# A change to a kernel

A Trainium2 kernel in raw Bass. Each change is traced through the code before it is run; then its result is given, and at the end why.

## The kernel

This version passes the check below. Parts that the changes do not touch are left out, as marked.

~~~python
import concourse.bass as bass
from concourse import mybir
from collections import namedtuple
from contextlib import ExitStack
F32 = mybir.dt.float32
F32R = mybir.dt.float32r
I32 = mybir.dt.int32
ALU = mybir.AluOpType
ACT = mybir.ActivationFunctionType
AX = mybir.AxisListType
P = 128
B = 16
N = 256
T = 16
L = 256
# ... lines 16 to 34 left out
    at = 0
# ... lines 36 to 48 left out
    def of(self, pair):
        return self.early[pair] if pair < len(self.early) else self.sem
    def at(self, pair, name):
        before = pair - len(self.early) if pair >= len(self.early) else 0
        return before * len(self.names) + self.names.index(name) + 1
    def mark(self, pair, name):
        turn = self.turns.get(pair, 0)
        assert self.names[turn] == name, (name, self.names[turn])
        self.turns[pair] = turn + 1
        return self.of(pair), 1
# ... lines 59 to 139 left out
        orders = [[n for q, n in out if q == p and n in CHAINS[c]] for p in range(PAIRS)]
# ... lines 141 to 152 left out
GROUPS = [f"{b}{lc}" for b in range(2) for lc in range(2)]
NO_TILE = ["xg", "rd", "Eexp", "rv0", "rv1", "nrm", "nrm2", "at0", "at1", "exp", "silu"] + ["V" + g for g in GROUPS] + CHAINS["tail"] + CHAINS["ffn"] + [n for c in ONCE for n in CHAINS[c]] + "lg r1 r2 r3 r4 cb".split()
RING = 4
def banks_of(name):
# ... lines 157 to 163 stand in the diff
        def sb(name, shape, dt=F32):
            return ctx.enter_context(nc.sbuf_tensor(name, shape, dt))
        def sem(name):
            return ctx.enter_context(nc.semaphore(name))
        with ExitStack() as loading:
            raw = loading.enter_context(nc.sbuf_tensor("raw_weights", [P, 2 * 768 + 4 * FF + CHUNKS * N], F32))[:, :]
        wqkv_l = sb("wqkv_l", [P, 2, 768], F32R)
        gate_l = sb("gate_l", [P, 2, FF], F32R)
        up_l = sb("up_l", [P, 2, FF], F32R)
        down_l = sb("down_l", [P, CHUNKS, N], F32R)
# ... lines 174 to 185 stand in the diff
        carrier = sb("carrier", [1, 6])
        iw1 = sb("iw1", [T, 18])
        wqkv_h = sb("wqkv_h", [P, 2, 768], F32R)
        wo_s = sb("wo_s", [P, 2, N])
        router = sb("router", [P, 2, 2, 16], F32R)
# ... lines 191 to 197 stand in the diff
        sl = sb("sl", [P, 512])[:, :]
        hb = sb("hb", [P, 512])[:, :]
        def small_at(name, rows=P):
            a, b = SMALL[name]
            return sm[0:rows, a:b]
        def const_at(name, rows=P):
            a, b = CONST[name]
            return cs[0:rows, a:b]
        ident = const_at("ident")
        def views(whole):
            place = [0]
            def part(*shape):
# ... lines 210 to 219 left out
        def conv_room(first, filters, x_f, little, rows):
            part = views(first)
            xT = part(2, 2, N)
# ... lines 223 to 228 left out
            te, eT, eq = (part(2 * T)[0:T].rearrange("p (b s) -> p b s", b=2) for i in range(3))
# ... lines 230 to 233 left out
            emax, esum = part(2)[0:T], part(2)[0:T]
            part = views(rows)
            return Room(
# ... lines 237 to 239 left out
                y_s=[v.rearrange("p (m c k s) -> p m c k s", m=2, c=2, k=3) for v in (y_f, first[:, 1024:2560])],
# ... lines 241 to 290 left out
        bank = [ctx.enter_context(nc.psum_tensor(f"ring{i}", [P, 512], F32)) for i in range(RING)]
# ... lines 292 to 295 left out
        def tile(p, name):
            return bank[PLACE[p, name] % RING]
        def x1_at(p):
            return kept[:, p % 3]
# ... lines 300 to 305 left out
        load = {n: sem("load_" + n) for n in ("first", "small", "rest", "graph", "blocks")}
# ... lines 307 to 315 left out
        out_stored = [sem(f"out_stored{i}") for i in range(3)]
        prep_dve = sem("prep_dve")
        prep_act = sem("prep_act")
        prep_pool = sem("prep_pool")
# ... lines 320 to 323 left out
        def filled_at(p, name):
            sig = filled[chain_of(name)]
            return sig.of(p), sig.at(p, name)
        def fill(p, name):
# ... lines 328 to 334 stand in the diff
            "p2": "th0 th1", "sp0": "ex00 ex01", "sp1": "ex10 ex11", "rv0": "ns00 ns01", "rv1": "ns10 ns11",
            "o0": "sg0", "o1": "sg1", "tc0": "relu0", "tc1": "relu1"}), early("conv_by_act"))
        conv_pool = Signal(sem("conv_by_pool"), ["rstd"], early("conv_by_pool"))
        conv_pe = Signal(sem("conv_by_pe"), in_order("conv", {"o0": "o00 o01"}), early("conv_by_pe"))
# ... lines 339 to 344 left out
        attn_dve = Signal(sem("attn_by_dve"), in_order("attn", {
            "tok0": norm_names["0"], "tok1": norm_names["1"], "nrm": "shift", "xl0": "lo0", "xl1": "lo1", "k0": "kmin0 k0",
# ... lines 347 to 371 left out
        READ_OUT = {"gn": [(conv_dve, "gm")], "M": [(conv_dve, "um")], "prod": [(conv_dve, "te")],
                    "Epre": [(conv_dve, "esub")], "Erep": [(conv_dve, "WE")], "lr": [(conv_act, "r21")],
                    "kt": [(attn_act, "kt")], "kv": [(attn_dve, "kvm")], "dent": [(attn_dve, "da")]}
        for b in BI:
            READ_OUT["xT" + b] = [(conv_act, "xT" + b)]
            READ_OUT["p2_" + b] = [(conv_dve, "pb" + b)]
            READ_OUT["sp" + b] = [(conv_act, f"ex{b}1")]
            READ_OUT["st" + b] = [(conv_dve, f"A{b}2")]
            READ_OUT["o" + b] = [(conv_act, "sg" + b)]
            READ_OUT["tc" + b] = [(conv_act, "relu" + b)]
            READ_OUT["tok" + b] = [(attn_act, f"nm{2 * int(b) + 1}")]
            READ_OUT["tk" + b] = [(route_act, f"nm{2 * int(b) + 1}")]
            READ_OUT["xl" + b] = [(attn_dve, "lo" + b)]
            READ_OUT["xn" + b] = [(route_dve, "lo" + b)]
            READ_OUT["q" + b] = [(attn_dve, "q" + b)]
            READ_OUT["k" + b] = [(attn_dve, "k" + b)]
# ... lines 388 to 394 stand in the diff
        def wait_fill(eng, i):
            turn, name = FILLS[i]
            for signal, result in READ_OUT[name]:
# ... lines 398 to 431 left out
        for half in (1, 0):
            feed_forward(gateT, gate_h, gate_l, 2 * wide, 0, half)
        EARLY_PIECES = len(PIECES)
        for half in (1, 0):
            feed_forward(gateT, gate_h, gate_l, 2 * wide, 1, half)
            for k in range(2):
                feed_forward(upT, up_h, up_l, 6 * wide, k, half)
        for k in (2, 3, 0, 1):
            third = slice(3 * k, 3 * k + 3)
            PIECES.append((down[3 * k * P:(3 * k + 3) * P, :].rearrange("(c j) n -> j c n", j=P), down_h[:, third, :], down_l[:, third, :],
                           raw[:, wide * (10 + k):wide * (11 + k)].rearrange("p (c n) -> p c n", c=3)))
# ... lines 443 to 449 stand in the diff
        def _(sp):
            for b in range(2):
                sp.dma_start(rooms[0].x_s[:, b], x_v[0, b]).then_inc(early_x_loaded[0], 16)
            sp.dma_start(cs[:, 0:256], consts[:, 0:256]).then_inc(load["first"], 16)
            sp.dma_start(sm[:, :], small).then_inc(load["small"], 16)
            sp.dma_start(cs[:, 256:], consts[:, 256:]).then_inc(load["rest"], 16)
            for b in range(2):
                sp.dma_start(rooms[1].x_s[:, b], x_v[1, b]).then_inc(early_x_loaded[1], 16)
# ... lines 458 to 464 stand in the diff
            for k in range(3):
                sp.dma_start(cheb_s[:, k], cheb[k].rearrange("(c m) n -> m c n", m=P)).then_inc(load["graph"], 16)
            sp.dma_start(wo_s[:, :, :], woT.rearrange("(c j) k -> j c k", j=P)).then_inc(load["graph"], 16)
            for i in range(len(PIECES)):
                if i == EARLY_PIECES:
                    sp.wait_ge(tail_dve.of(1), tail_dve.at(1, "n30"))
                    sp.wait_ge(tail_pool.of(1), tail_pool.at(1, "n31"))
                sp.dma_start(PIECES[i][3], PIECES[i][0]).then_inc(piece_loaded[i], 16)
            def prefetch(p):
                sp.wait_ge(tail_pool.of(p - 1), tail_pool.at(p - 1, "xb1"))
                for b in range(2):
                    sp.dma_start(rooms[ROOMS - 1].x_s[:, b], x_v[p, b]).then_inc(x_loaded, 16)
            def store(p, b):
                done = second_half if b else ffn_dve
                sp.wait_ge(done.of(p), done.at(p, f"out{b}"))
                sp.dma_start(out_v[p, b], x1_at(p)[:, :, b, :]).then_inc(out_stored[p % 3], 16)
            def keep_rows(p):
                sp.wait_ge(route_act.of(p), route_act.at(p, "cb"))
                sp.dma_start(rows_kept[p % 2], comb[:, :]).then_inc(rows_written, 16)
                sp.wait_ge(rows_written, 16 * (p + 1))
            def spread_denominators(p):
                sp.wait_ge(attn_dve.of(p), attn_dve.at(p, "dr"))
                by_head = dens_kept[p % 2]
                sp.dma_start(by_head.rearrange("h (q l) -> q h l", l=P), rdh).then_inc(dens_written, 16)
                sp.wait_ge(dens_written, 16 * (p + 1))
                for c in range(2):
                    sp.dma_start(rd_s[:, c, :], by_head[8 * c:8 * c + 8].unsqueeze(1).to_broadcast([8, 16, 512])).then_inc(dens_spread, 16)
            def spread_rows(p, r):
                j = ROUTED_STEPS[r]
                if p or r > 1:
                    user = (p, ROUTED_STEPS[r - 2]) if r > 1 else (p - 1, ROUTED_STEPS[r - 2])
                    sp.wait_ge(ffn_dve.of(user[0]), ffn_dve.at(user[0], f"w{user[1]}"))
                first = 2 * chunks_of(j)[0]
                toks = slice(j // HALF * L, (j // HALF + 1) * L)
                for e in range(2):
                    source = rows_kept[p % 2].rearrange("(c e) l -> e c l", e=2)[e, first // 2:first // 2 + 2, toks]
                    sp.dma_start(over[64 * e:64 * e + 64, r % 2].rearrange("p (c l) -> p c l", c=2),
                                 source.unsqueeze(0).to_broadcast([64, 2, L])).then_inc(over_loaded[r % 2], 16)
# ... lines 503 to 515 left out
            for i in range(3):
                sp.wait_ge(out_stored[i], 32 * len(range(i, PAIRS, 3)))
        @block.gpsimd
        def _(pool):
            pool.memset(minus_half[:, :], -0.5).then_inc(prep_pool, 1)
# ... lines 521 to 527 stand in the diff
            pool.memset(etake[:, :, :], FILLER).then_inc(prep_pool, 1)
            pool.memset(v_s[:, :, :, :, :], 0.0).then_inc(prep_pool, 1)
            pool.wait_ge(prep_pool, 1)
            def front(p, name):
                g = room(p)
                if name == "gn":
                    pool.wait_ge(conv_dve.of(p), conv_dve.at(p, "gvar"))
                    pool.tensor_tensor(g.grstd[:, :], g.gvar[:, :], minus_half[:, 0:4], ALU.pow).then_inc(*conv_pool.mark(p, "rstd"))
                if name == "xb":
                    if p == 0:
                        pool.wait_ge(load["small"], 16)
                    pool.wait_ge(conv_dve.of(p), conv_dve.at(p, "xg3"))
                    beta = small_at("beta").unsqueeze(1).to_broadcast([P, 2, T]).unsqueeze(2).to_broadcast([P, 2, T, T])
                    for b in range(2):
                        pool.wait_ge(*filled_at(p, f"o{b}"))
                        pool.tensor_tensor(g.xb[b].rearrange("p (m f t) -> p m f t", m=2, t=T), g.x_s[:, b].rearrange("p m (f t) -> p m f t", t=T),
                                           beta, ALU.add).then_inc(*tail_pool.mark(p, f"xb{b}"))
                if name == "z1":
                    gm = small_at("gamma").unsqueeze(1).to_broadcast([P, 2, T]).unsqueeze(2).to_broadcast([P, 2, T, T])
                    for b in range(2):
                        pool.wait_ge(tail_dve.of(p), tail_dve.at(p, f"sub{b}"))
                        pool.wait_ge(tail_act.of(p), tail_act.at(p, f"sq{b}"))
                        pool.tensor_tensor(rows_of(p, b), rows_of(p, b), gm, ALU.mult).then_inc(*tail_pool.mark(p, f"zg{b}"))
                if name == "z3":
                    pool.wait_ge(tail_dve.of(p), tail_dve.at(p, f"y{NEWTON - 1}"))
                    pool.wait_ge(tail_pool.of(p), tail_pool.at(p, "zg1"))
                    pool.tensor_tensor(rows_of(p, 1), rows_of(p, 1), per_row(g.vrstd[:, 1]), ALU.mult).then_inc(*tail_pool.mark(p, "n11"))
                    pool.wait_ge(tail_pool.of(p), tail_pool.at(p, "n11"))
                    pool.wait_ge(tail_pool.of(p), tail_pool.at(p, "xb1"))
                    pool.tensor_tensor(rows_of(p, 1), rows_of(p, 1), g.xb[1].rearrange("p (m o t) -> p m o t", m=2, t=T), ALU.add).then_inc(*tail_pool.mark(p, "n31"))
# ... lines 558 to 563 left out
            def ffn(p, kind, j):
                if kind == "w":
                    pool.wait_ge(ffn_act.of(p), ffn_act.at(p, f"hi{j}"))
                    pool.tensor_tensor(hl[:, j % 2, :], hb, hh[:, j % 2, :].bitcast(F32), ALU.subtract).then_inc(*ffn_pool.mark(p, f"lo{j}"))
            run((pool, front, lambda p, name: None, ffn))
        @block.scalar
        def _(act):
            act.wait_ge(load["small"], 16)
            act.activation(router[:, :, 0, :], small_at("router").rearrange("p (k e) -> p k e", k=2), ACT.Copy).then_inc(prep_act, 1)
            def split(i):
                act.wait_ge(piece_loaded[i], 16)
                act.activation(PIECES[i][1], PIECES[i][3], ACT.Copy).then_inc(piece_high, 1)
            def heads(ps, c):
                return ps.rearrange("p (lc j e) -> p (lc j) e", lc=2, e=32)[:, :, 16 * c:16 * c + 16]
            def front(p, name):
                if name in CHAINS["high"]:
                    split(int(name[4:]))
                    return
# ... lines 582 to 595 stand in the diff
                if name in ("Y0", "Y1"):
                    b = int(name[1])
                    if b == 0 and p >= ROOMS:
# ... lines 599 to 606 stand in the diff
                if name == "Epre":
                    act.wait_ge(conv_dve.of(p), conv_dve.at(p, "esub"))
                    act.activation(g.eT[:, :, :], g.eT[:, :, :], ACT.Tanh, scale=0.125).then_inc(*conv_act.mark(p, "expE"))
                if name == "lr":
                    act.activation(g.l2, t[:, 0:N], ACT.Copy).then_inc(*conv_act.mark(p, "l2"))
                    for b in range(2):
                        act.activation(g.r2[64 * b:64 * b + T, :], t[64 * b + 32:64 * b + 32 + T, 0:N], ACT.Copy).then_inc(*conv_act.mark(p, f"r2{b}"))
                if name == "p2":
                    for b in range(2):
                        act.wait_ge(conv_dve.of(p), conv_dve.at(p, f"pb{b}"))
                        act.activation(g.th[:, b], g.th[:, b], ACT.Tanh, scale=0.5).then_inc(*conv_act.mark(p, f"th{b}"))
                if name in ("sp0", "sp1"):
                    b = int(name[2])
                    act.wait_ge(conv_dve.of(p), conv_dve.at(p, f"smax{b}"))
                    for kc in range(2):
                        act.activation(g.sT[:, b, kc, :], t[:, kc * N:(kc + 1) * N], ACT.Exp, bias=g.smax[:, b, kc:kc + 1],
                                       accum_out=g.ssum[:, b, kc:kc + 1]).then_inc(*conv_act.mark(p, f"ex{b}{kc}"))
                if name in ("rv0", "rv1"):
                    b = int(name[2])
                    act.wait_ge(conv_dve.of(p), conv_dve.at(p, f"rinv{b}"))
                    for kc in range(2):
                        act.activation(g.sT[:, b, kc, :], g.sT[:, b, kc, :], ACT.Copy, scale=g.rinv[:, b, kc:kc + 1]).then_inc(*conv_act.mark(p, f"ns{b}{kc}"))
                if name in ("o0", "o1"):
                    b = int(name[1])
# ... lines 631 to 638 stand in the diff
                if name == "silu":
                    act.activation(carrier[:, 4 + p % 2:5 + p % 2], carrier[:, 1:2], ACT.Silu)
                if name == "z1":
                    for b in range(2):
                        act.wait_ge(tail_dve.of(p), tail_dve.at(p, f"sub{b}"))
                        act.activation(g.zsq[:, b].rearrange("p (m r) -> p m r", m=2), x1_at(p)[:, :, b, :], ACT.Square).then_inc(*tail_act.mark(p, f"sq{b}"))
                if name in ("nrm", "nrm2"):
                    sig, own_sig, tiles = (attn_dve, attn_act, ["tok0", "tok1"]) if name == "nrm" else (route_dve, route_act, ["tk0", "tk1"])
                    act.wait_ge(sig.of(p), sig.at(p, "shift"))
                    for q in range(4):
                        act.activation(xt[:, q // 2, q % 2, :], tile(p, tiles[q // 2])[:, (q % 2) * N:(q % 2 + 1) * N], ACT.Identity,
                                       bias=shift[:, q:q + 1], scale=trs[:, q:q + 1]).then_inc(*own_sig.mark(p, f"nm{q}"))
                if name in ("xl0", "xl1"):
                    c = int(name[2])
                    act.activation(normed_h[p % 2][:, c, :], t[:, :], ACT.Copy).then_inc(*attn_act.mark(p, f"hi{c}"))
# ... lines 654 to 657 left out
                if name == "q1":
                    for c in range(2):
                        act.wait_ge(attn_dve.of(p), attn_dve.at(p, f"q{c}"))
                        act.activation(q_eo[:, 0, c, :], q_f[:, c, :], ACT.Copy, scale=const_at("even")).then_inc(*attn_act.mark(p, f"qe{c}"))
                        act.activation(q_eo[:, 1, c, :], q_f[:, c, :], ACT.Copy, scale=const_at("odd")).then_inc(*attn_act.mark(p, f"qo{c}"))
                if name in ("v0", "v1"):
                    b = int(name[1])
                    act.activation(v_s[:, b].rearrange("p c j e -> p (c j) e")[:, :, 0:16], heads(t[:, :], 0), ACT.Copy).then_inc(*attn_act.mark(p, f"ve{b}"))
                    act.activation(v_s[:, b].rearrange("p c j e -> p (c j) e")[:, :, 32:48], heads(t[:, :], 1), ACT.Copy).then_inc(*attn_act.mark(p, f"vo{b}"))
                if name == "kt":
                    act.activation(ktok[:, :], t[:, :], ACT.Copy).then_inc(*attn_act.mark(p, "kt"))
                if name in ("xn0", "xn1"):
                    c = int(name[2])
                    act.activation(normed_h[p % 2][:, c, :], t[:, :], ACT.Copy).then_inc(*route_act.mark(p, f"hi{c}"))
            def route(p, name):
# ... lines 673 to 678 left out
                if name == "cb":
                    if p:
                        act.wait_ge(rows_written, 16 * p)
                    act.activation(comb[:, :], t[0:EXPERTS, :], ACT.Copy).then_inc(*route_act.mark(p, "cb"))
            def ffn(p, kind, j):
# ... lines 684 to 688 left out
                if kind == "w":
                    act.wait_ge(ffn_dve.of(p), ffn_dve.at(p, f"w{j}" if routed(j) else f"h{j}"))
                    act.activation(hh[:, j % 2, :], hb, ACT.Copy).then_inc(*ffn_act.mark(p, f"hi{j}"))
            run((act, front, route, ffn))
        @block.vector
        def _(dve):
            def prepare():
                dve.wait_ge(load["small"], 16)
                dve.wait_ge(load["first"], 16)
                dve.tensor_scalar(ve_h[:, :, :], small_at("ve", T).unsqueeze(1).to_broadcast([T, 4, T]), 0.5, None, ALU.mult).then_inc(prep_dve, 1)
                dve.tensor_copy(iw1[:, 0:16], const_at("ident", T)[:, 0:16]).then_inc(prep_dve, 1)
                dve.tensor_copy(iw1[:, 16:17], small_at("w1", T)).then_inc(prep_dve, 1)
# ... lines 701 to 708 stand in the diff
                dve.tensor_tensor(low, whole, high.bitcast(F32), ALU.subtract).then_inc(piece_low, 1)
            def layer_stats(p, sig, t, b):
                for lc in range(2):
                    q = 2 * b + lc
                    dve.bn_stats(tst[:, q, :], t[:, lc * N:(lc + 1) * N]).then_inc(*sig.mark(p, f"bs{q}"))
            def gather_stats(p, sig):
# ... lines 715 to 719 left out
                dve.tensor_scalar(tve[:, :], tmv[:, :, 1], 1e-5, None, ALU.add).then_inc(*sig.mark(p, "ve"))
            def norm_shift(p, sig, pool_sig):
                dve.wait_ge(pool_sig.of(p), pool_sig.at(p, "rstd"))
                dve.scalar_tensor_tensor(shift[:, :], tmv[:, :, 0], -1.0, trs[:, :], ALU.mult, ALU.mult).then_inc(*sig.mark(p, "shift"))
            def own(sig, p, name):
                dve.wait_ge(sig.of(p), sig.at(p, name))
            def front(p, name):
# ... lines 727 to 732 left out
                if name in ("M", "prod", "Epre", "Erep", "sp0", "sp1", "tok0", "tok1", "xl0", "xl1",
                            "k0", "k1", "q0", "q1", "kv", "dent", "wo0", "wo1", "tk0", "tk1", "xn0", "xn1"):
                    dve.wait_ge(*filled_at(p, name))
# ... lines 736 to 766 left out
                    dve.tensor_reduce(g.ab[:, 0, 0:T], g.um.rearrange("p (s f) -> p s f", f=T), AX.X, ALU.add).then_inc(*cv.mark(p, "sums"))
# ... lines 768 to 770 left out
                if name == "prod":
                    dve.tensor_tensor(g.te[:, :, :], t[0:T, 0:32].rearrange("p (b s) -> p b s", b=2),
                                      small_at("be", T).unsqueeze(1).to_broadcast([T, 2, T]), ALU.add).then_inc(*cv.mark(p, "te"))
                if name == "Epre":
                    e = t[0:T, 0:32].rearrange("p (b s) -> p b s", b=2)
                    dve.tensor_reduce(g.emax[:, :], e, AX.X, ALU.max).then_inc(*cv.mark(p, "emax"))
                    own(cv, p, "emax")
                    dve.tensor_tensor(g.eT[:, :, :], e, g.emax[:, :].unsqueeze(2).to_broadcast([T, 2, T]), ALU.subtract).then_inc(*cv.mark(p, "esub"))
                if name == "Eexp":
                    dve.wait_ge(conv_act.of(p), conv_act.at(p, "expE"))
                    dve.tensor_scalar(g.eq[:, :, :], g.eT[:, :, :], -1.0, 1.0, ALU.mult, ALU.add).then_inc(*cv.mark(p, "e1"))
                    own(cv, p, "e1")
                    dve.reciprocal(g.eq[:, :, :], g.eq[:, :, :]).then_inc(*cv.mark(p, "e2"))
                    own(cv, p, "e2")
                    dve.scalar_tensor_tensor(g.eT[:, :, :], g.eT[:, :, :], 1.0, g.eq[:, :, :], ALU.add, ALU.mult).then_inc(*cv.mark(p, "e3"))
                    own(cv, p, "e3")
                    dve.tensor_tensor(g.eT[:, :, :], g.eT[:, :, :], g.eT[:, :, :], ALU.mult).then_inc(*cv.mark(p, "e4"))
                    own(cv, p, "e4")
                    dve.tensor_tensor(g.eT[:, :, :], g.eT[:, :, :], g.eT[:, :, :], ALU.mult).then_inc(*cv.mark(p, "e5"))
                    own(cv, p, "e5")
                    dve.tensor_reduce(g.esum[:, :], g.eT[:, :, :], AX.X, ALU.add).then_inc(*cv.mark(p, "esum"))
                    own(cv, p, "esum")
                    dve.reciprocal(g.emax[:, :], g.esum[:, :]).then_inc(*cv.mark(p, "erec"))
                    own(cv, p, "erec")
                    dve.tensor_tensor(g.eTx, g.eT[:, :, :].unsqueeze(3).to_broadcast([T, 2, T, T]),
                                      g.emax[:, :].unsqueeze(2).to_broadcast([T, 2, T]).unsqueeze(3).to_broadcast([T, 2, T, T]), ALU.mult).then_inc(*cv.mark(p, "ET"))
                if name == "Erep":
                    if p == 0:
                        dve.wait_ge(prep_pool, PREP_POOL)
                    e = t[:, 0:128].rearrange("p (q s) -> p q s", q=4)
                    dve.tensor_scalar(g.ab[:, :, 32:48], e[:, :, 0:16], small_at("w3"), None, ALU.mult).then_inc(*cv.mark(p, "EW"))
# ... lines 802 to 810 stand in the diff
                    dve.wait_ge(*filled_at(p, name))
# ... lines 812 to 817 stand in the diff
                if name in ("rv0", "rv1"):
                    b = int(name[2])
                    dve.wait_ge(conv_act.of(p), conv_act.at(p, f"ex{b}1"))
                    dve.reciprocal(g.rinv[:, b, :], g.ssum[:, b, :]).then_inc(*cv.mark(p, f"rinv{b}"))
                if name in ("st0", "st1"):
                    b = int(name[2])
                    dve.wait_ge(*filled_at(p, name))
# ... lines 825 to 827 left out
                    for k in range(3):
                        if b and k < 2:
                            dve.wait_ge(conv_pe.of(p), conv_pe.at(p, f"o0{k}"))
                        if b and k == 2:
                            dve.wait_ge(*filled_at(p, "o0"))
                        dve.tensor_tensor(g.a_s[:, k].rearrange("p c n -> p (c n)"), t[:, :], cheb_s[:, k].rearrange("p c n -> p (c n)"), ALU.mult).then_inc(*cv.mark(p, f"A{b}{k}"))
                if name == "z1":
                    for b in range(2):
                        dve.wait_ge(conv_act.of(p), conv_act.at(p, f"relu{b}"))
                        dve.tensor_reduce(g.msum[:, b].rearrange("p (m o) -> p m o", m=2), rows_of(p, b), AX.X, ALU.add).then_inc(*tl.mark(p, f"sum{b}"))
                    for b in range(2):
                        own(tl, p, f"sum{b}")
                        dve.scalar_tensor_tensor(rows_of(p, b), per_row(g.msum[:, b]), -1.0 / T, rows_of(p, b), ALU.mult, ALU.add).then_inc(*tl.mark(p, f"sub{b}"))
                if name == "z2":
                    for b in range(2):
                        dve.wait_ge(tail_act.of(p), tail_act.at(p, f"sq{b}"))
                        dve.tensor_reduce(g.vsum[:, b].rearrange("p (m o) -> p m o", m=2), g.zsq[:, b].rearrange("p (m o t) -> p m o t", m=2, t=T),
                                          AX.X, ALU.add).then_inc(*tl.mark(p, f"vs{b}"))
# ... lines 846 to 961 left out
                dve.tensor_tensor(pairs[:, :, 3:5], g[:, :, 0:2], g[:, :, 2:4], ALU.add).then_inc(*rt.mark(p, "p2"))
# ... lines 963 to 1003 left out
            def ffn(p, kind, j):
# ... lines 1005 to 1015 left out
                if kind == "out":
# ... lines 1017 to 1021 left out
                    dve.tensor_tensor(kept_half, d_ps[:, :].rearrange("p (m l) -> p m l", m=2), kept_half, ALU.add).then_inc(*(second_half if j else ffn_dve).mark(p, f"out{j}"))
            run((dve, front, route, ffn))
        @block.tensor
        def _(pe):
            pe.wait_ge(load["first"], 16)
# ... lines 1027 to 1030 left out
            def scores(p, name):
                b, lc = map(int, name[1:])
                cols = slice(b * L + lc * P, b * L + lc * P + P)
                for n in banks_of(name):
                    wait_bank(pe, p, n)
                for c in range(2):
                    for j, n in enumerate(banks_of(name)):
                        rows = slice(32 * j, 32 * j + 32)
                        last = pe.matmul(tile(p, n)[:, 2 * c * P:(2 * c + 2) * P], k_f[rows, c, cols], q_eo[rows, :, c, cols],
                                         start=True, stop=True, tile_position=(32 * j, 0))
                last.then_inc(*fill(p, name))
            def filter_products(p, name):
                g = room(p)
                b = int(name[1])
                for n in banks_of(name):
                    wait_bank(pe, p, n)
                for m in range(2):
                    for c in range(2):
# ... lines 1049 to 1055 stand in the diff
                b, lc = map(int, name[1:])
                pe.wait_ge(attn_dve.of(p), attn_dve.at(p, f"S{name[1:]}_3"))
                if (b, lc) == (0, 0) and p:
                    pe.wait_ge(route_act.of(p - 1), route_act.at(p - 1, "cb"))
                for c in range(2):
                    for odd in range(2):
                        for j in range(4):
                            rows = slice(32 * j, 32 * j + 32)
                            last = pe.matmul(num[rows, c * L + lc * P:c * L + lc * P + P], v_s[:, b, lc, 4 * c + j, 16 * odd:16 * odd + 32],
                                             p_s[:, j, (2 * c + odd) * P:(2 * c + odd + 1) * P], start=(lc == 0 and c == 0 and odd == 0),
                                             stop=(odd == 1), skip_group_check=True, tile_position=(0, 32 * j))
                last.then_inc(*pv_done.mark(p, name))
            def front(p, name):
# ... lines 1069 to 1075 left out
                if name == "gn":
                    pe.wait_ge(conv_dve.of(p), conv_dve.at(p, "m2"))
                    pe.matmul(t[:, 0:8], const_at("mean8"), g.mv[:, :, :].rearrange("p q s -> p (q s)"), start=True, stop=True).then_inc(*fill(p, name))
                if name in ("xT0", "xT1"):
                    b = int(name[2])
                    for c in range(2):
                        for m in range(2):
                            if c == 0:
                                pe.wait_ge(conv_dve.of(p), conv_dve.at(p, f"xg{2 * b + m}"))
                            last = pe.transpose(t[:, c * N + m * P:c * N + (m + 1) * P], g.xg[:, b, m, c * P:(c + 1) * P], ident)
                    last.then_inc(*fill(p, name))
                if name == "M":
                    if p == 0:
                        pe.wait_ge(load["small"], 16)
                    pe.wait_ge(conv_dve.of(p), conv_dve.at(p, "xg3"))
                    sides = small_at("sides").rearrange("p (m q f) -> p m q f", m=2, q=2)
                    for m in range(2):
                        for b in range(2):
                            for side in range(2):
                                q = 2 * b + side
                                last = pe.matmul(t[32 * q:32 * q + 32, 0:256], sides[:, m, side], g.xg[:, b, m, :], start=(m == 0), stop=(m == 1),
                                                 skip_group_check=True, tile_position=(0, 32 * q))
# ... lines 1098 to 1104 stand in the diff
                    pe.wait_ge(conv_dve.of(p), conv_dve.at(p, "left1"))
                    for b in range(2):
                        last = pe.matmul(t[0:T, b * T:(b + 1) * T], g.ab[0:T, 2 * b, 0:T], g.ab[0:T, 2 * b + 1, 0:T], start=True, stop=True)
                    last.then_inc(*fill(p, name))
                if name == "Epre":
                    if p == 0:
                        pe.wait_ge(prep_dve, 6)
                    pe.wait_ge(conv_act.of(p), conv_act.at(p, "thE"))
                    pe.matmul(t[0:4 * T, 0:32], ve_h[:, :, :].rearrange("p r s -> p (r s)"), g.te[:, :, :].rearrange("p b s -> p (b s)"), start=True, stop=True).then_inc(*fill(p, name))
                if name == "Erep":
                    pe.wait_ge(conv_dve.of(p), conv_dve.at(p, "ET"))
# ... lines 1116 to 1120 left out
                if name == "lr":
                    pe.wait_ge(conv_dve.of(p), conv_dve.at(p, "WE"))
                    for c in range(2):
                        for b in range(2):
                            last = pe.matmul(t[64 * b:64 * b + 64, 0:N], g.ab[:, 2 * b + c, :], g.xT[:, b, c, :], start=(c == 0), stop=(c == 1),
                                             skip_group_check=True, tile_position=(0, 64 * b))
                    last.then_inc(*fill(p, name))
                if name == "p2":
                    pe.wait_ge(conv_act.of(p), conv_act.at(p, "r21"))
                    for n in banks_of(name):
                        wait_bank(pe, p, n)
                    for m in range(2):
                        for b in range(2):
                            rows = slice(64 * b, 64 * b + T)
                            last = pe.matmul(tile(p, f"p2_{b}")[:, m * N:(m + 1) * N], g.r2[rows, m * P:(m + 1) * P], g.l2[rows, :], start=True, stop=True,
                                             tile_position=(64 * b, 0))
                    last.then_inc(*fill(p, name))
# ... lines 1138 to 1144 stand in the diff
                            last = pe.matmul(t[:, kc * N:(kc + 1) * N], vs_s[:, jc, kc * P:(kc + 1) * P], g.th[:, b, jc, :], start=(jc == 0), stop=(jc == 1))
                    last.then_inc(*fill(p, name))
                if name in ("st0", "st1"):
                    b = int(name[2])
                    pe.wait_ge(conv_act.of(p), conv_act.at(p, f"ns{b}1"))
                    for kc in range(2):
                        for ic in range(2):
                            last = pe.transpose(t[:, ic * N + kc * P:ic * N + (kc + 1) * P], g.sT[:, b, kc, ic * P:(ic + 1) * P], ident)
                    last.then_inc(*fill(p, name))
                if name in ("o0", "o1"):
                    b = int(name[1])
                    pe.wait_ge(conv_act.of(p), conv_act.at(p, f"y{b}3"))
                    for k in range(3):
                        pe.wait_ge(conv_dve.of(p), conv_dve.at(p, f"A{b}{k}"))
                        for m in range(2):
                            for c in range(2):
                                last = pe.matmul(t[:, c * N:(c + 1) * N], g.y_s[b][:, m, c, k], g.a_s[:, k, m, :],
                                                 start=(k == 0 and m == 0 and c == 0), stop=(k == 2 and m == 1), skip_group_check=True)
                        if b == 0 and k < 2:
                            last.then_inc(*conv_pe.mark(p, f"o0{k}"))
# ... lines 1165 to 1182 stand in the diff
                    b = int(name[-1])
                    if name[1] == "o":
                        done = tail_pool if b else tail_dve
                        pe.wait_ge(done.of(p), done.at(p, f"n3{b}"))
                    else:
                        pe.wait_ge(attn_dve.of(p), attn_dve.at(p, "x21"))
                    for lc in range(2):
                        for c in range(2):
                            last = pe.transpose(t[:, lc * N + c * P:lc * N + (c + 1) * P], x1_at(p)[:, c, b, lc * P:(lc + 1) * P], ident)
                    last.then_inc(*fill(p, name))
                if name in ("xl0", "xl1", "xn0", "xn1"):
# ... lines 1194 to 1206 left out
                if name in ("v0", "v1"):
# ... lines 1208 to 1211 left out
                    for lc in range(2):
                        cols = slice(b * L + lc * P, b * L + (lc + 1) * P)
# ... lines 1214 to 1257 left out
            def route(p, name):
                t = num
                if name == "lg":
                    pe.wait_ge(route_dve.of(p), route_dve.at(p, "lo1"))
                    for q in range(4):
                        cols = slice(q * P, (q + 1) * P)
# ... lines 1264 to 1272 left out
            def ffn(p, kind, j):
                toks = slice(j // HALF * L, (j // HALF + 1) * L)
                pair = chunks_of(j)
                if kind == "gu":
# ... lines 1277 to 1290 left out
                    for t, wh, wl, result in zip(gate_up(p, j), (gate_h, up_h), (gate_l, up_l), "gu"):
                        for x, chunk in enumerate(pair):
                            cols = slice(chunk * P, (chunk + 1) * P)
# ... lines 1294 to 1296 left out
                if kind in ("dn", "dn_last"):
# ... lines 1298 to 1304 left out
                    for x, chunk in enumerate(pair):
                        part = slice(x * L, (x + 1) * L)
                        for m in range(2):
                            rows = slice(m * P, (m + 1) * P)
# ... lines 1309 to 1312 left out
def kernel(**inputs):
# ... lines 1314 to 1319 left out
    def rows(v):
# ... lines 1321 to 1335 left out
    small = _np.concatenate([
        sides, weigh_sides, by_tf(a["L0_conv_W3"][:, None]),
        by_tf(a["L0_conv_W2"]), short(a["L0_conv_W1"][:, None]), short(a["L0_conv_V_e"].T), short(a["L0_conv_b_e"][0].T),
        rows(a["L0_conv_tb"][None]), rows(a["L0_conv_rb"][None]), rows(a["L0_conv_gamma"][None]), rows(a["L0_conv_beta"][None]),
        a["L1_attn_bo"].reshape(2, P).T, a["L1_ffn_router_w"].T.reshape(2, P, 16).transpose(1, 0, 2).reshape(P, 32),
        rows(a["L1_ffn_correction_bias"][None])], axis=1)
    p = _np.arange(P)
    c = {
        "ident": p[:, None] == p[None], "mean8": (p[:, None] // 8 == p[None] // 8) / 8.0,
        "heads16": p[:, None] // 16 == p[None] // 16, "causal": p[:, None] <= p[None],
        "even": (p[:, None] // 16) % 2 == 0, "odd": (p[:, None] // 16) % 2 == 1,
# ... lines 1347 to 1362 stand in the diff
        "upT": _np.concatenate([a["L1_ffn_up_w"].transpose(1, 0, 2).reshape(256, -1), a["L1_ffn_shared_up_w"].T], axis=1),
        "down": _np.concatenate([a["L1_ffn_down_w"].reshape(-1, 256), a["L1_ffn_shared_down_w"].T], axis=0),
    }
    nc = _bacc.Bacc("TRN2", target_bir_lowering=False, num_devices=1, dynamic_dma_scratch_size=4096)
    arrays, args = {}, {}
    for name, v in given.items():
        v = _np.ascontiguousarray(v)
        arrays[f"in_{name}"] = v
        args[name] = nc.dram_tensor(f"in_{name}", v.shape, _mybir.dt.from_np(v.dtype), kind="ExternalInput").ap()
    args["out"] = nc.dram_tensor("out_x", a["x"].shape, F32, kind="ExternalOutput").ap()
    graph_attention_moe(nc, **args)
    r = _run(nc, [arrays], core_ids=[0])
    return r.results[0]["out_x"]
~~~

## The check

Each version is built for the chip and then run in the instruction-level simulator with its race detector on. The run must end, and the outputs must be finite and agree with the reference within bounds. A version can fail by a data race, a semaphore race, a deadlock, NaN or inf, wrong values, a read of memory that it has not written, or a refusal by the build. The simulator fills memory that was never written with NaN and refuses most reads of bytes that still belong to an earlier tile.

## Change 1, to the kernel above

~~~diff
--- before.py
+++ after.py
@@ -157,7 +157,7 @@
     return [f"{name}_{j}" for j in range({"S": 4, "Y": 4, "p2": 2}.get(name if name == "p2" else "" if name == "rd" else name[0], 0))] or [name]
 FILLS = [(p, t) for p, n in PROGRAM if n not in NO_TILE for t in banks_of(n)]
 PLACE = {f: i for i, f in enumerate(FILLS)}
-def graph_attention_moe(nc, x, out, small, consts, cheb, theta, residual, tconv, vsT, bsT, wqkvT, woT, gateT, upT, down):
+def graph_attention_moe(nc, x, out, small, consts, cheb, theta, tconv, vsT, bsT, wqkvT, woT, gateT, upT, down):
     x_v = x.rearrange("(p b) (c n) f t -> p b n c (f t)", b=2, n=P)
     out_v = out.rearrange("(p b) (c n) f t -> p b n c (f t)", b=2, n=P)
     with ExitStack() as ctx:
@@ -174,12 +174,9 @@
         sm = sb("small_parameters", [P, N_SMALL])
         cs = sb("constants", [P, N_CONST])
         cheb_s = sb("cheb_s", [P, 3, 2, N])
-        theta_s = sb("theta_s", [P, 3, 2, T])
-        residual_s = sb("residual_s", [P, T, 8])
+        theta_s = sb("theta_s", [P, 4, 2, T])
         tconv_s = sb("tconv_s", [P, T, 10])
-        bias = sb("bias", [P, T])
-        bias_h = sb("bias_h", [P, T], F32R)
-        bias_hl = sb("bias_hl", [P, T], F32R)
+        bias = sb("bias", [P, 2, T])
         vs_s = sb("vs_s", [P, 2, N])
         bs_s = sb("bs_s", [P, 2, N])
         ve_h = sb("ve_h", [T, 4, T])
@@ -191,7 +188,6 @@
         gate_h = sb("gate_h", [P, 2, FF], F32R)
         up_h = sb("up_h", [P, 2, FF], F32R)
         down_h = sb("down_h", [P, CHUNKS, N], F32R)
-        ones = sb("ones", [P, P], F32R)
         over = sb("weights_over_hidden", [P, 2, 512])
         rdh = sb("one_over_denominator", [P, P])[:, :]
         kept = sb("kept", [P, 3, 2, 2, L])
@@ -328,7 +324,7 @@
             return filled[chain_of(name)].mark(p, name)
         conv_dve = Signal(sem("conv_by_dve"), in_order("conv", {
             "gn": "bn0 bn1 bn2 bn3 ag0 ag1 ag2 ag3 msq m2 gm gsq gvar", "xg": "xg0 xg1 xg2 xg3",
-            "M": "um sums left0 right1 left1", "prod": "te", "Epre": "emax esub", "Eexp": "e1 e2 e3 e4 e5 esum erec ET", "Erep": "EW WE", "p2": "pb0 pb1",
+            "M": "um sums left0 right1 left1", "prod": "te", "Epre": "emax esub", "Eexp": "e1 e2 e3 e4 e5 esum erec ET", "Erep": "EW WE", "p2": "pb0 pb1", "Y0": "r00 r01 r02 r03", "Y1": "r10 r11 r12 r13", "tc0": "res0", "tc1": "res1",
             "sp0": "smax0", "sp1": "smax1", "rv0": "rinv0", "rv1": "rinv1", "st0": "A00 A01 A02", "st1": "A10 A11 A12"}), early("conv_by_dve"))
         conv_act = Signal(sem("conv_by_act"), in_order("conv", {
             "xT0": "xT0", "xT1": "xT1", "Y0": "y00 y01 y02 y03", "Y1": "y10 y11 y12 y13", "prod": "thE", "Epre": "expE", "lr": "l2 r20 r21",
@@ -388,7 +384,7 @@
             READ_OUT["v" + b] = [(attn_act, "vo" + b)]
             READ_OUT["wo" + b] = [(attn_dve, "x2" + b)]
             for j in range(4):
-                READ_OUT[f"Y{b}_{j}"] = [(conv_act, f"y{b}{j}")]
+                READ_OUT[f"Y{b}_{j}"] = [(conv_dve, f"r{b}{j}")]
         for g in GROUPS:
             for n in banks_of("S" + g):
                 READ_OUT[n] = [(attn_dve, n)]
@@ -443,7 +439,7 @@
         ONE_PART = 3 + 5
         BOTH_PARTS = 3 + 8
         ROUTED_DOWN = {2: 13, 3: 14, 4: 14, 5: 14}
-        PREP_POOL = 11
+        PREP_POOL = 10
         assert len(PIECES) == len(CHAINS["high"]) == len(CHAINS["low"])
         block = ctx.enter_context(nc.Block())
         @block.sync
@@ -458,7 +454,6 @@
             for b in range(2):
                 sp.dma_start(rooms[2].x_s[:, b], x_v[2, b]).then_inc(x_loaded, 16)
             sp.dma_start(theta_s[:, :, :, :], theta).then_inc(load["blocks"], 16)
-            sp.dma_start(residual_s[:, :, :], residual).then_inc(load["blocks"], 16)
             sp.dma_start(tconv_s[:, :, :], tconv).then_inc(load["blocks"], 16)
             sp.dma_start(vs_s[:, :, :], vsT.rearrange("(c j) k -> j c k", j=P)).then_inc(load["graph"], 16)
             sp.dma_start(bs_s[:, :, :], bsT.rearrange("(c j) k -> j c k", j=P)).then_inc(load["graph"], 16)
@@ -521,7 +516,6 @@
             pool.memset(carrier[:, 1:2], 0.0).then_inc(prep_pool, 1)
             for r in rooms:
                 pool.memset(r.ab[:, :, :], 0.0).then_inc(prep_pool, 1)
-            pool.memset(bias_hl[:, :].bitcast(F32), 0.0).then_inc(prep_pool, 1)
             pool.memset(gs[:, :, :], FILLER).then_inc(prep_pool, 1)
             pool.memset(gtake[:, :, :], FILLER).then_inc(prep_pool, 1)
             pool.memset(es[:, :, :], FILLER).then_inc(prep_pool, 1)
@@ -582,14 +576,11 @@
                 g = room(p)
                 t = tile(p, name) if (p, name) in PLACE else None
                 if t is not None:
-                    act_reads = name in ("xT0", "xT1", "lr", "o0", "o1", "tc0", "tc1", "xl0", "xl1", "xn0", "xn1", "kt", "q0", "q1", "k0", "k1", "v0", "v1")
+                    act_reads = name in ("xT0", "xT1", "lr", "o0", "o1", "xl0", "xl1", "xn0", "xn1", "kt", "q0", "q1", "k0", "k1", "v0", "v1")
                     if act_reads:
                         act.wait_ge(*filled_at(p, name))
                 if name == "M" and p == 0:
-                    act.wait_ge(prep_dve, 6)
-                    act.wait_ge(prep_pool, 6)
-                    act.activation(bias_h[:, :], bias[:, :], ACT.Copy).then_inc(prep_act, 1)
-                    act.activation(bias_hl[64:65, :], bias[64:65, :], ACT.Copy).then_inc(prep_act, 1)
+                    act.wait_ge(prep_pool, 2)
                 if name in ("xT0", "xT1"):
                     b = int(name[2])
                     act.activation(g.xT[:, b].rearrange("p c n -> p (c n)"), t[:, :], ACT.Copy).then_inc(*conv_act.mark(p, name))
@@ -599,8 +590,8 @@
                         act.wait_ge(tail_dve.of(p - 1), tail_dve.at(p - 1, "n30"))
                     act.wait_ge(*filled_at(p, name))
                     for j, n in enumerate(banks_of(name)):
-                        act.activation(g.y_s[b].rearrange("p m c k s -> p (m c k) s")[:, :, 32 * j:32 * j + 32],
-                                       tile(p, n)[:, 0:384].rearrange("p (q s) -> p q s", s=32), ACT.Copy).then_inc(*conv_act.mark(p, f"y{b}{j}"))
+                        act.activation(g.y_s[b].rearrange("p m c k s -> p (m c) k s")[:, :, :, 32 * j:32 * j + 32],
+                                       tile(p, n)[:, :].rearrange("p (q k s) -> p q k s", k=4, s=32)[:, :, 0:3, :], ACT.Copy).then_inc(*conv_act.mark(p, f"y{b}{j}"))
                 if name == "prod":
                     act.wait_ge(conv_dve.of(p), conv_dve.at(p, "te"))
                     act.activation(g.te[:, :, :], g.te[:, :, :], ACT.Tanh, scale=0.5).then_inc(*conv_act.mark(p, "thE"))
@@ -631,8 +622,7 @@
                     act.activation(g.sg[:, b].rearrange("p c n -> p (c n)"), t[:, :], ACT.Relu).then_inc(*conv_act.mark(p, f"sg{b}"))
                 if name in ("tc0", "tc1"):
                     b = int(name[2])
-                    if p >= 3:
-                        act.wait_ge(out_stored[p % 3], 32 * (p // 3))
+                    act.wait_ge(conv_dve.of(p), conv_dve.at(p, f"res{b}"))
                     act.activation(x1_at(p)[:, :, b, :], t[:, :].rearrange("p (m r) -> p m r", m=2), ACT.Relu).then_inc(*conv_act.mark(p, f"relu{b}"))
                 if name == "exp":
                     act.activation(carrier[:, 2 + p % 2:3 + p % 2], carrier[:, 1:2], ACT.Exp)
@@ -701,8 +691,8 @@
                 dve.tensor_copy(iw1[:, 17:18], small_at("w1", T)).then_inc(prep_dve, 1)
                 dve.wait_ge(prep_act, 1)
                 dve.tensor_tensor(router[:, :, 1, :], small_at("router").rearrange("p (k e) -> p k e", k=2), router[:, :, 0, :].bitcast(F32), ALU.subtract).then_inc(prep_dve, 1)
-                dve.tensor_tensor(bias[:, :], small_at("tb"), small_at("rb"), ALU.add).then_inc(prep_dve, 1)
-                dve.tensor_scalar(ones[:, :], ident, 0.0, 1.0, ALU.mult, ALU.add).then_inc(prep_dve, 1)
+                dve.tensor_tensor(bias[:, :, :], small_at("tb").unsqueeze(1).to_broadcast([P, 2, T]), small_at("rb").unsqueeze(1).to_broadcast([P, 2, T]),
+                                  ALU.add).then_inc(prep_dve, 1)
             def split(i):
                 _, high, low, whole = PIECES[i]
                 dve.wait_ge(piece_high, i + 1)
@@ -802,9 +792,6 @@
                     dve.tensor_tensor(g.ab[:, :, 0:16], small_at("w2").unsqueeze(1).to_broadcast([P, 4, T]), e[:, :, 16:17].to_broadcast([P, 4, T]), ALU.mult).then_inc(*cv.mark(p, "WE"))
                 if name == "lr" and p == 0:
                     dve.wait_ge(load["rest"], 16)
-                    dve.wait_ge(prep_act, 3)
-                    dve.wait_ge(prep_dve, 6)
-                    dve.tensor_tensor(bias_hl[96:97, :], bias[96:97, :], bias_h[96:97, :].bitcast(F32), ALU.subtract).then_inc(prep_dve, 1)
                     dve.wait_ge(load["graph"], 96)
                     dve.tensor_scalar(vs_s[:, :, :], vs_s[:, :, :], 0.5, None, ALU.mult).then_inc(prep_dve, 1)
                 if name == "p2":
@@ -812,6 +799,24 @@
                     for b in range(2):
                         dve.tensor_tensor(g.th[:, b].rearrange("p c n -> p (c n)"), tile(p, f"p2_{b}")[:, :], bs_s[:, :, :].rearrange("p c n -> p (c n)"),
                                           ALU.add).then_inc(*cv.mark(p, f"pb{b}"))
+                if name in ("Y0", "Y1"):
+                    b = int(name[1])
+                    if p == 0 and not b:
+                        dve.wait_ge(prep_dve, 6)
+                    if p >= 3:
+                        dve.wait_ge(out_stored[p % 3], 32 * (p // 3))
+                    for j, n in enumerate(banks_of(name)):
+                        dve.wait_ge(conv_act.of(p), conv_act.at(p, f"y{b}{j}"))
+                        by_k = tile(p, n)[:, :].rearrange("p (m c k s) -> p m c k s", m=2, c=2, k=4)
+                        dve.tensor_tensor(x1_at(p)[:, :, b, :].rearrange("p m (c s) -> p m c s", c=2)[:, :, :, 32 * j:32 * j + 32], by_k[:, :, :, 3, :],
+                                          bias[:, :, :].rearrange("p t o -> p (t o)").unsqueeze(1).to_broadcast([P, 2, 2 * T]).unsqueeze(1).to_broadcast([P, 2, 2, 2 * T]),
+                                          ALU.add).then_inc(*cv.mark(p, f"r{b}{j}"))
+                if name in ("tc0", "tc1"):
+                    b = int(name[2])
+                    dve.wait_ge(*filled_at(p, name))
+                    own(cv, p, f"r{b}3")
+                    by_o = t[:, :].rearrange("p (m o t) -> p m o t", m=2, t=T)
+                    dve.tensor_tensor(by_o, by_o, x1_at(p)[:, :, b, :].rearrange("p m (t o) -> p m o t", o=T), ALU.add).then_inc(*cv.mark(p, f"res{b}"))
                 if name in ("sp0", "sp1"):
                     b = int(name[2])
                     dve.tensor_reduce(g.smax[:, b, :], t[:, :].rearrange("p (c n) -> p c n", c=2), AX.X, ALU.max, negate=True).then_inc(*cv.mark(p, f"smax{b}"))
@@ -1049,7 +1054,7 @@
                         q = 2 * m + c
                         for j, n in enumerate(banks_of(name)):
                             rows = slice(32 * j, 32 * j + 32)
-                            last = pe.matmul(tile(p, n)[:, q * 96:(q + 1) * 96], g.xT[rows, b, c, m * P:(m + 1) * P],
+                            last = pe.matmul(tile(p, n)[:, q * P:(q + 1) * P], g.xT[rows, b, c, m * P:(m + 1) * P],
                                              theta_s[rows, :, :, :].rearrange("p k t o -> p (k t o)"), start=True, stop=True, tile_position=(32 * j, 0))
                 last.then_inc(*fill(p, name))
             def weigh(p, name):
@@ -1098,7 +1103,7 @@
                     last.then_inc(*fill(p, name))
                 if name in ("Y0", "Y1"):
                     if p == 0:
-                        pe.wait_ge(load["blocks"], 48)
+                        pe.wait_ge(load["blocks"], 32)
                     pe.wait_ge(conv_act.of(p), conv_act.at(p, f"xT{name[1]}"))
                     filter_products(p, name)
                 if name == "prod":
@@ -1138,7 +1143,7 @@
                 if name in ("sp0", "sp1"):
                     b = int(name[2])
                     if p == 0:
-                        pe.wait_ge(prep_dve, 9)
+                        pe.wait_ge(prep_dve, 7)
                     pe.wait_ge(conv_act.of(p), conv_act.at(p, f"th{b}"))
                     for kc in range(2):
                         for jc in range(2):
@@ -1165,18 +1170,11 @@
                     last.then_inc(*fill(p, name))
                 if name in ("tc0", "tc1"):
                     b = int(name[2])
-                    if p == 0:
-                        pe.wait_ge(prep_dve, 8)
-                        pe.wait_ge(prep_pool, 6)
                     pe.wait_ge(conv_act.of(p), conv_act.at(p, f"sg{b}"))
                     by_o = t[:, :].rearrange("p (m o t) -> p m o t", m=2, t=T)
-                    pe.matmul(by_o, ones[:, :], bias_hl[:, :].unsqueeze(1).to_broadcast([P, 2, T]).unsqueeze(3).to_broadcast([P, 2, T, T]),
-                              start=True, stop=False, skip_group_check=True)
                     for m in range(2):
                         cols = slice(m * P, (m + 1) * P)
-                        for c in range(2):
-                            pe.matmul(by_o[:, m, :, 8 * c:8 * c + 8], g.xT[:, b, c, cols], residual_s[:, :, :], start=False, stop=False, skip_group_check=True)
-                        pe.matmul(by_o[:, m, :, 0:9], g.sg[:, b, 0, cols], tconv_s[:, :, 1:10], start=False, stop=False, skip_group_check=True)
+                        pe.matmul(by_o[:, m, :, 0:9], g.sg[:, b, 0, cols], tconv_s[:, :, 1:10], start=(m == 0), stop=False, skip_group_check=True)
                         last = pe.matmul(by_o[:, m, :, 7:16], g.sg[:, b, 1, cols], tconv_s[:, :, 0:9], start=False, stop=True, skip_group_check=True)
                     last.then_inc(*fill(p, name))
                 if name in ("tok0", "tok1", "tk0", "tk1"):
@@ -1347,16 +1345,15 @@
         "heads": _np.concatenate([p[:, None] // 16 + 8 * h == _np.arange(32)[None] for h in range(2)], axis=1),
     }
     consts = _np.concatenate([c[n].astype(f32) for n in CONST], axis=1)
-    theta = _np.zeros((8, T, 3, 2, T), f32)
-    residual = _np.zeros((8, T, T, 8), f32)
+    theta = _np.zeros((8, T, 4, 2, T), f32)
     tconv = _np.zeros((8, T, T, 10), f32)
     for t in range(8):
-        theta[t, :, :, t % 2, :] = a["L0_conv_Theta"].transpose(1, 0, 2)
-        residual[t, :, :, t] = a["L0_conv_rw"].T
+        theta[t, :, 0:3, t % 2, :] = a["L0_conv_Theta"].transpose(1, 0, 2)
+        theta[t, :, 3, t % 2, :] = a["L0_conv_rw"].T
         tconv[t, :, :, t:t + 3] = a["L0_conv_tw"][:, :, 0, ::-1].transpose(1, 0, 2)
-    theta, residual, tconv = (v.reshape((P,) + v.shape[2:]) for v in (theta, residual, tconv))
+    theta, tconv = (v.reshape((P,) + v.shape[2:]) for v in (theta, tconv))
     given = {
-        "x": a["x"], "small": small, "consts": consts, "cheb": a["L0_conv_cheb"], "theta": theta, "residual": residual, "tconv": tconv,
+        "x": a["x"], "small": small, "consts": consts, "cheb": a["L0_conv_cheb"], "theta": theta, "tconv": tconv,
         "vsT": a["L0_conv_V_s"].T, "bsT": a["L0_conv_b_s"][0].T,
         "wqkvT": _np.concatenate([a["L1_attn_Wq"].T, a["L1_attn_Wk"].T, a["L1_attn_Wv"].T], axis=1), "woT": a["L1_attn_Wo"].T,
         "gateT": _np.concatenate([a["L1_ffn_gate_w"].transpose(1, 0, 2).reshape(256, -1), a["L1_ffn_shared_gate_w"].T], axis=1),
~~~

### Trace

1. Hunks in order.
- Signature drops `residual`.
- `theta_s` becomes [P,4,2,T]; `residual_s`, `bias_h`, `bias_hl`, `ones` go; `bias` becomes [P,2,T].
- `conv_dve` gains r00..r13, res0, res1.
- READ_OUT of `Y{b}_{j}` moves to DVE `r{b}{j}`; READ_OUT of tc stays `relu`.
- PREP_POOL 11 to 10, one memset removed; one "blocks" DMA removed.
- ACT: tc leaves `act_reads`; at M only `prep_pool` ≥ 2; the Y copy reads k=0:3; tc waits `res{b}`, no `out_stored`.
- DVE prepare: `ones` gone, `bias` broadcast; lr loses one op and two waits.
- New DVE Y (reads Y banks, writes `kept`) and tc (writes the tc bank in place).
- PE: Y outputs 128 wide, blocks 48 to 32, `prep_dve` 9 to 7, tc loses bias and residual matmuls and two waits.
- Host: `rw` goes into theta slot 3.

2. `prep_dve` count. Old: ve_h 1, three iw1 copies 2 to 4, router 5, bias 6, ones 7, bias_hl 8, vs_s 9; the old waits 8 (tc) and 9 (sp) fit this count. New: bias 6, vs_s 7. PE sp waits 7, DVE Y0 waits 6 for `bias`, PE Epre waits 6. All are reachable and name the right op.

3. `prep_pool`. minus_half 1, carrier 2, three rooms 3 to 5, bias_hl 6, gs, gtake, es, etake, v_s 7 to 11: this matches the old 11 and 6. The new total is 10. ACT now waits 2, which covers `carrier[:, 1:2]`. Did the old wait 6 also cover the `ab` memsets? DVE writes `ab` at M ("sums") without going through that ACT wait; the DVE lines before it are left out and unchanged. Can `prep_pool` ≥ 2 be met by other increments? All come from Pool engine instructions, and `pool.wait_ge(prep_pool, 1)` and the old 6 are partial counts of the same kind; the second increment is carrier's. `v_s` is written by ACT at v0; neither 6 nor 2 covers memset 11, so that order runs through DVE's PREP_POOL wait at Erep, retained.

4. Removed `dve.wait_ge(prep_act, 3)` guarded only `bias_h`. "blocks" has two DMAs now, 2×16 = 32, the full count; `tconv_s` is covered because PE waits at Y for p == 0, before tc. The removed tc waits guarded `bias_hl`, `ones`.

5. PE Y shapes. `theta_s` flattens to 4·2·16 = 128 columns; q = 0..3 fills columns 0:512, exactly one bank, each with start=True. Per the Trainium skill, PSUM page, a first matmul clears bits and not data, so earlier q blocks stay. Row tile j has its own bank. Column order is q = 2m + c, then k, then s = (t', o). Rows 32j..32j+32 hold t = 2j, 2j+1 within half c; theta row (t, f) is nonzero at t % 2, so slot 3 gives the residual at time 8c + 2j + t', output o.

6. ACT Y copy. Output `p (m c) k s` sliced to [P,4,3,32]; input [P,4,3,32] with steps 128, 32, 1. Three free dims each; m and c merge as contiguous. Same values as before.

7. DVE Y write. `x1_at(p)[:, :, b, :]` is [P,2,256]; split (c s) gives s = 128, slice 32j:32j+32, position c·128 + 32j + t'·16 + o = (8c + 2j + t')·16 + o, a (t o) layout. Input `by_k[:, :, :, 3, :]` is [P,2,2,32] in PSUM; the bias is [P,2,2,32] by broadcast over m and c. One PSUM input, three free dims. j = 0..3 covers all 256 columns for both m. `bias` was indexed by o in the old matmul (`unsqueeze(3)` broadcast over t), consistent.

8. Y bank collision? DVE reads bank j after `y{b}{j}`, which follows `act.wait_ge(*filled_at(p, name))`. ACT meanwhile reads bank j+1, another bank. Reuse of bank j waits `r{b}{j}`, which implies `y{b}{j}`. Closed.

9. Is the slot of `kept` free at Y? Slot p % 3 was last used by pair p−3. For p = 3: wait `out_stored[0]` ≥ 32, both stores of pair 0; p = 6: 64; p = 7: `out_stored[1]` ≥ 64. Stores follow ffn `out{b}`, the last access of that pair. For p < 3, whether `kept` overlays the released `raw` bytes depends on allocation: `kept` follows the float32r low and high weights and other tensors, and raw spans 2·768 + 4·FF + CHUNKS·N words, the same as wqkv_l, gate_l, up_l, down_l together. Correction to the worry: raw is released before those are allocated, so `kept` lies beyond that span.

10. Deadlock from the earlier wait? The `out_stored` wait moves from ACT at tc(p) to DVE at Y0(p), earlier in the conv chain. `out0` of pair p−3 is marked on `ffn_dve` and `out1` on `second_half`, both by DVE itself. If PROGRAM places Y0(p) before `out1`(p−3) in DVE's stream, DVE waits for ever. SP must also issue `store(p-3, b)` without first waiting on something after Y0(p). Evidence: ACT at Y0 for p ≥ ROOMS waits `tail_dve` n30 of p−1, and `prefetch(p)` waits `xb1` of p−1, so steady-state conv(p) runs after tail(p−1), presumably alongside ffn of p−2 or the end of p−3. For the early pairs three rooms are loaded up front; pair 3 needs `xb1` of pair 2. With three slots, the interleave of ffn(0) against conv(3) decides this. PROGRAM and the SP order are left out; the printed lines show no cycle.

11. New tc accumulation. m = 0: first matmul start=True clears the bank's bits, writes t 0:9; the second writes t 7:16, adding on 7, 8 and overwriting 9:16. m = 1, start=False: bits are clear from the m = 0 start, so t 0:9 overwrites, then 7, 8 add. Bits are set only on addressed columns, as that page states for strided outputs. All 512 columns are written.

12. DVE tc. It waits the fill and `r{b}3` (own engine), reads the bank and `kept` as `p m (t o) -> p m o t`, matching step 7, and writes fp32 in place: one PSUM input, a 4-byte write. ACT relu waits `res{b}`, reads the bank, overwrites `kept` in (o t) layout after DVE's read completes. r{b}0..2 precede r{b}3 on DVE's FIFO queue. The bank's reuse waits `relu`. Later matmuls into that bank open with start flags as before.

13. Lost reader of `g.xT`: tc no longer reads it, which removes a hazard only. `y_s[1]` overlays `first[:, 1024:2560]`, unchanged. Mark order follows `in_order("conv")`, and the new names sit under chain names Y0, Y1, tc0, tc1 already used by `conv_act`.

14. Weighing. Counts, layouts, bits and bank waits all close. The riskiest new access is DVE's write of `kept` at Y, closed by `dve.wait_ge(out_stored[p % 3], 32 * (p // 3))`; that same wait carries the one open risk, a deadlock dependent on unprinted order. The forecast is a pass.

Verdict before the run: it passes the check (chance of passing: 62 in 100).

### Result

The version passed the check. It also gave the right result on a Trainium2 chip.

## Why change 1 passed

A near version failed with a data race:

~~~text
PsumBankConflict: PSUM bank conflict (core 0): DVE READ(ring2) and the earlier Activation READ(ring2) both use PSUM bank 2, partitions 0-31, and nothing orders them: the earlier instruction is Activation instruction #6 and engine DVE is only synchronized with Activation instructions through #4.
Prior Instruction I-793 : ACT Activation wait:S[conv_tile_filled_of_pair0]>=5 out=[dt.float32@shared_set+4608:[[7680, 128], [128, 12], [1, 32]]] in=[dt.float32@ring2_set:[[512, 128], [128, 4], [1, 96]], 0, 1, 0] func=ActivationFunctionType.Copy  update:S[conv_by_act_of_pair0]++1
[cut]
~~~

From that version to this one:

~~~diff
--- before.py
+++ after.py
@@ -385,5 +385,5 @@
             READ_OUT["wo" + b] = [(attn_dve, "x2" + b)]
             for j in range(4):
-                READ_OUT[f"Y{b}_{j}"] = [(conv_act, f"y{b}{j}"), (conv_dve, f"r{b}{j}")]
+                READ_OUT[f"Y{b}_{j}"] = [(conv_dve, f"r{b}{j}")]
         for g in GROUPS:
             for n in banks_of("S" + g):
@@ -802,5 +802,4 @@
                 if name in ("Y0", "Y1"):
                     b = int(name[1])
-                    dve.wait_ge(*filled_at(p, name))
                     if p == 0 and not b:
                         dve.wait_ge(prep_dve, 6)
@@ -808,4 +807,5 @@
                         dve.wait_ge(out_stored[p % 3], 32 * (p // 3))
                     for j, n in enumerate(banks_of(name)):
+                        dve.wait_ge(conv_act.of(p), conv_act.at(p, f"y{b}{j}"))
                         by_k = tile(p, n)[:, :].rearrange("p (m c k s) -> p m c k s", m=2, c=2, k=4)
                         dve.tensor_tensor(x1_at(p)[:, :, b, :].rearrange("p m (c s) -> p m c s", c=2)[:, :, :, 32 * j:32 * j + 32], by_k[:, :, :, 3, :],
~~~

The change gives each `Y` bank a second reader: DVE takes slot `by_k[:, :, :, 3, :]` while ACT copies slots `0:3`. The columns are disjoint, but the Trainium skill, page "PSUM — Partial Sum Buffer", states that two engines on one bank and quadrant at once collide, read against read and at different columns included.

The line that keeps it right is `dve.wait_ge(conv_act.of(p), conv_act.at(p, f"y{b}{j}"))`, one per bank. DVE reads bank j only after ACT's copy of bank j has completed. That copy follows `act.wait_ge(*filled_at(p, name))`, so the PE fill is covered too. ACT moves on to bank j+1, a different tile among `RING = 4`.

The near version had only `dve.wait_ge(*filled_at(p, name))`, so both readers started from the same PE signal with no order between them. The message shows this. I-793 is an ACT `Copy` of `ring2` with 4 runs of 96 columns at step 128, the `Y` copy, and it is Activation instruction #6. DVE was synchronized with ACT only through #4. The printed message does not name the DVE read. The only wait that the repair adds stands before the new `Y` `tensor_tensor`, and with it the run passed.

With the per-bank wait, `r{b}{j}` implies `y{b}{j}`, so `READ_OUT` needs only the DVE mark to free the bank.

The trace in hindsight. Step 8 decided it: DVE reads bank j after `y{b}{j}`, the wait the near version lacked. Step 4 is false in one word: `dve.wait_ge(prep_act, 3)` guarded more than `bias_h`. It also put ACT's write of `bias_hl[64:65, :]` before PE's tc matmul, through `prep_dve` 8, and Pool's memset of `bias_hl` before DVE's write of `bias_hl[96:97, :]`. The change removes `bias_hl` too, so the verdict stands. The counts 6 and 7 for `prep_dve`, 10 for `prep_pool`, 32 for "blocks", 128 theta columns, and 32 and 64 for `out_stored` recount as written. Step 3 rested on left-out lines for the room count and for the order of the `ab` and `v_s` memsets. Step 9 guessed where `kept` lies against `raw`; the allocator and the sizes `FF` and `CHUNKS` are not printed. Step 10 rested on the left-out PROGRAM; the run ended, so the moved `out_stored` wait closes no cycle.

To carry over. When a change adds a second engine that reads a PSUM bank and quadrant which another engine already reads, check that one reader is ordered after the other's read, for example by a wait on the other's completion mark for that bank or on a later mark of that engine's compute; a shared wait on the PE fill does not order them, and disjoint columns do not help.
